# A change to a kernel

A Trainium2 kernel in raw Bass. Each change is traced through the code before it is run; then its result is given, and at the end why.

## The inputs

The reference program's inputs, by name, type and shape:

~~~text
x: float32 [4, 256, 128]
ctx_1024: float32 [4, 1601, 128]
fside_BxSxS2_0: float32 [4, 256, 1601]
mask_Bx1x1xS2_ff0: float32 [4, 1, 1, 1601]
L0_attn_Wqkv: float32 [384, 128]
L0_attn_Wo: float32 [128, 128]
L0_xattn_Wq: float32 [4, 128, 16, 64]
L0_xattn_Wk: float32 [4, 128, 16, 64]
L0_xattn_Wv: float32 [4, 128, 16, 64]
L0_xattn_Wo: float32 [4, 16, 64, 128]
L0_xattn_Wth: float32 [4, 1, 32]
L0_xattn_bth: float32 [4, 32]
L0_xattn_Wto: float32 [4, 32, 1]
L0_xattn_bto: float32 [4, 1]
L0_xattn_Wf1: float32 [4, 128, 512]
L0_xattn_bf1: float32 [4, 512]
L0_xattn_Wf2: float32 [4, 512, 128]
L0_xattn_bf2: float32 [4, 128]
L0_ffn_Wg: float32 [8, 128]
L0_ffn_W1: float32 [8, 256, 128]
L0_ffn_W2: float32 [8, 128, 256]
L0_ffn_W3: float32 [8, 256, 128]
~~~

## The kernel

This version passes the check below. Parts that the changes do not touch are left out, as marked.

~~~python
from contextlib import ExitStack
import concourse.bass as bass
from concourse import mybir
F32 = mybir.dt.float32
F32R = mybir.dt.float32r
ALU = mybir.AluOpType
ACT = mybir.ActivationFunctionType
P = 128
B, S, D, T = 4, 256, 128, 1601
FT = S // P
L, HEADS, HD, HID = 4, 16, 64, 32
STEPS = L * B
PAIRS = HEADS // 2
UNITS = HEADS * FT
TT = -(-T // P)
LAST = T - (TT - 1) * P
TE = T + T % 2
TG = 4
CUT = 1024
FILT, FB = 512, 4
SH, SHD, GH = 16, 8, 4
SG = SH // GH
E, EH, CAP = 8, 256, 128
TOK = B * S
TILES = TOK // P
BIG = 3.0e38
START = ["XN1", "Q0", "QK0"]
OPENING = [(None, "VO", "Q"), (None, "QK0"), ("PV",), ("PV",)]
MIDDLE = [("PV", "VO", "Q"), ("PV", "QK"), ("PV", "OT"), ("PV", "Y")]
FINAL = [("PV", "VO"), ("PV", "XN1"), ("PV", "OT", "Q"), ("PV", "Y", "QK")]
SECOND = [("PV", "VO", "Q", "XN2"), ("PV", "QK", "H0"), ("PV", "OT", "H1"), ("PV", "Y", "Y2", "Y3")]
def flat(kind):
    return [name for slot in kind for name in slot if name]
AHEAD = 2
PER_PAIR = len(flat(MIDDLE))
OPENED = len(START) + len(flat(OPENING)) + PER_PAIR
AT_FINAL = PER_PAIR * (PAIRS - 1 - AHEAD)
AT_FIRST = AT_FINAL + len(flat(FINAL))
AT_SECOND = AT_FIRST + PER_PAIR
TASKS = AT_SECOND + len(flat(SECOND))
assert TASKS % 2 == 0
NORMS = 2
CHAIN_SA = 3 + 4
CHAIN_STEP = 2 * 4 + 1
def task_number(s, local):
    return OPENED + s * TASKS + local
def opening(emit):
    first = len(START)
    emit(0, 0, 0, OPENING, first, first % 2, first - 1)
    second = first + len(flat(OPENING))
    emit(0, 1, 1, MIDDLE, second, second % 2, first + flat(OPENING).index("QK0"))
def turn_of(s, emit, each_j):
    def one(step, p, parity, kind, local, odd, qk_local):
        emit(step, p, parity, kind, task_number(s, local), (OPENED + odd) % 2, task_number(s, qk_local))
    qk = flat(MIDDLE).index("QK")
    with each_j(0, (PAIRS - 1 - AHEAD) // 2) as j:
        for half in range(2):
            one(s, 2 * j + AHEAD + half, half, MIDDLE, 2 * PER_PAIR * j + PER_PAIR * half, PER_PAIR * half,
                2 * PER_PAIR * j + PER_PAIR * (half - 1) + qk)
    one(s, PAIRS - 2, 0, MIDDLE, AT_FINAL - PER_PAIR, AT_FINAL - PER_PAIR, AT_FINAL - 2 * PER_PAIR + qk)
    one(s, PAIRS - 1, 1, FINAL, AT_FINAL, AT_FINAL, AT_FINAL - PER_PAIR + qk)
    one(s + 1, 0, 0, MIDDLE, AT_FIRST, AT_FIRST, AT_FINAL + flat(FINAL).index("QK"))
    one(s + 1, 1, 1, SECOND, AT_SECOND, AT_SECOND, AT_FIRST + qk)
def pair_of(name, p, parity):
    if name in ("Q", "QK", "QK0"):
        return p + 1, 1 - parity
    if name in ("OT", "Y"):
        return p - 1, 1 - parity
    return p, parity
def weights_row(s, p):
    step, pair = (s, p) if p < PAIRS else (s + 1, p - PAIRS)
    return (step // B * PAIRS + pair) % (L * PAIRS)
def build(nc, d):
    with ExitStack() as ctx:
        def sb(name, shape):
            return ctx.enter_context(nc.sbuf_tensor(name, shape, F32))
        def sem(name):
            return ctx.enter_context(nc.semaphore(name))
        psum = ctx.enter_context(nc.psum_tensor("banks", [P, 8, 512], F32))
# ... lines 80 to 84 left out
        xs = sb("xs", [P, B, FT, D])
        x_sa = sb("x_sa", [P, B, FT, D])
        dist = sb("dist", [P, 2, FT, T])
# ... lines 88 to 90 left out
        nb_cur = sb("nb_cur", [P, FT, T])
        ctxT = sb("ctxT", [P, 2, 2, TE])
        ctxT_in = sb("ctxT_in", [P, T])
        prob = sb("prob", [P, 2, T])
        probT = sb("probT", [P, 2, TT, P])
        ctxN = sb("ctxN", [P, 2, TT, P])
# ... lines 97 to 102 left out
        xcur = sb("xcur", [P, FT, D])
# ... lines 104 to 113 left out
        OT = sb("OT", [P, 4, P])
# ... lines 115 to 120 left out
        def sems(*names):
            return [sem(n) for n in names]
        (const_ld, coef_ld, x_ld, xT_ld, out_st) = sems("const_ld", "coef_ld", "x_ld", "xT_ld", "out_st")
        (dist_ld, gate_ld, sa_ri, mo_n, carried) = sems("dist_ld", "gate_ld", "sa_ri", "mo_n", "carried")
# ... lines 125 to 135 left out
         sa_pv, sa_on, sa_oT, sa_oTc, sa_y) = sems(
            "sa_qkv", "sa_rope", "sa_turned", "sa_qkT", "sa_qm", "sa_scores", "sa_scored", "sa_exp", "sa_pT",
            "sa_pTc", "sa_pv", "sa_on", "sa_oT", "sa_oTc", "sa_y")
        (mo_x, mo_xT, mo_xTc, mo_sc, mo_scc, mo_max, mo_e, mo_w, mo_wT, mo_wTc, mo_h, mo_sil, mo_g, mo_y,
         mo_acc, out_ready) = sems(
            "mo_x", "mo_xT", "mo_xTc", "mo_sc", "mo_scc", "mo_max", "mo_e", "mo_w", "mo_wT", "mo_wTc", "mo_h",
            "mo_sil", "mo_g", "mo_y", "mo_acc", "out_ready")
        flatD1 = dist[:, 1].rearrange("p a b -> p (a b)")
        cos = flatD1[:, 0:4 * D].rearrange("p (a b) -> p a b", a=FT)
        sin = flatD1[:, 4 * D:8 * D].rearrange("p (a b) -> p a b", a=FT)
        wqkvT = flatD1[:, 8 * D:11 * D]
        woT = flatD1[:, 11 * D:12 * D]
        cmask = flatD1[:, 12 * D:15 * D]
        sa_x = flatD1[:, 15 * D:17 * D].rearrange("p (a b) -> p a b", a=FT)
        sa_xT = flatD1[:, 17 * D:19 * D]
        hmask = sb("hmask", [P, SH])
        flatT = probT[:, :, :, :].rearrange("p a b c -> p (a b c)")
        flatV = ctxN[:, 0].rearrange("p a b -> p (a b)")
        qkr = flatT[:, 0:512].rearrange("p (a b) -> p a b", a=2)
        rot1 = flatT[:, 512:1024].rearrange("p (a b) -> p a b", a=2)
        rot2 = flatT[:, 1024:1536].rearrange("p (a b) -> p a b", a=2)
        v_sa = flatT[:, 1536:1792].rearrange("p (a b) -> p a b", a=2)
        qkT = flatT[:, 1792:2304].rearrange("p (a b) -> p a b", a=2)
        o_sa = flatT[:, 2304:2560].rearrange("p (a b) -> p a b", a=2)
        oT_sa = flatT[:, 2560:2816]
        qm = flatV[:, 0:1024].rearrange("p (a b) -> p a b", a=GH)
        flatP = prob[:, :, :].rearrange("p a b -> p (a b)")
        s_sa = flatP[:, 0:1536].rearrange("p (a b) -> p a b", a=GH)
        pT_sa = flatP[:, 1536:3072].rearrange("p (a b) -> p a b", a=GH)
        nm_sa = sb("nm_sa", [P, 2, GH])
        rs_sa = sb("rs_sa", [P, 2, GH])
        ri_sa = sb("ri_sa", [P, 2, GH])
        flatR = relu[:, :, :, :].rearrange("p a b c -> p (a b c)")
        flatD = dist[:, :, :, :].rearrange("p a b c -> p (a b c)")
# ... lines 170 to 185 left out
        sm8 = sb("sm8", [E, 4])
        tick = sb("tick", [P, 1])
        wT = sb("wT", [P, TILES, E])
        x_tiles = d["x"].rearrange("b (t p) d -> b p t d", p=P)
        f_tiles = d["fside"].rearrange("b (t p) k -> b p t k", p=P)
        def tiles_of(g):
            return range(4 * g, min(4 * g + 4, TT))
        def rows_of(t):
            return P if t < TT - 1 else LAST
        block = ctx.enter_context(nc.Block())
        def apart(eng):
            eng.sem_inc(carried, 1)
        @block.sync
        def _(sp):
# ... lines 200 to 202 left out
            sp.sem_inc(on_done, 4)
            sp.sem_inc(mm_copied, 2)
            sp.sem_inc(term_done, 2)
            for dst, name in ((ident[:], "ident"), (wqkvT, "wqkvT"), (woT, "woT"), (hmask[:], "hmask"),
                              (cmask, "cmask"), (cos, "cos"), (sin, "sin")):
                sp.dma_start(dst, d[name]).then_inc(const_ld, 16)
            for dst, name in ((coef[:, 0], "wth"), (coef[:, 1], "bth"), (negc[:], "wto"), (nbto[:], "bto")):
                sp.dma_start(dst, d[name].to_broadcast(dst.shape)).then_inc(coef_ld, 16)
            sp.dma_start(maskb[:], d["mask"][0].to_broadcast([P, T])).then_inc(mask_ld, 16)
            sp.dma_start(dist[:, 0], f_tiles[0]).then_inc(dist_ld, 16)
            sp.wait_ge(nmask_done, 1)
            sp.dma_start(maskb[:], d["mask"][1].to_broadcast([P, T])).then_inc(mask_ld, 16)
            with sp.Fori(0, B) as b:
                sp.dma_start(sa_xT, d["xT"][b]).then_inc(xT_ld, 16)
                sp.dma_start(sa_x, x_tiles[b]).then_inc(x_ld, 16)
                sp.wait_ge(x_written, b + 1)
                apart(sp)
            sp.wait_ge(dist_ld, 16)
            sp.dma_start(dist[:, 1], f_tiles[1]).then_inc(dist_ld, 16)
            for p in range(2):
                sp.dma_start(wpair[:, p], d["wpair"][p]).then_inc(w_ld[p], 16)
            def load_ctxT(s):
                sp.dma_start(ctxT_in[:], d["ctxT"][s % B]).then_inc(ctxT_ld, 16)
            def load_ctxN(s, parity):
                rows = d["ctx"][s % B]
                whole = (TT - 1) * P
                sp.dma_start(ctxN[:, parity, 0:TT - 1], rows[0:whole].rearrange("(t p) d -> p t d", p=P)
                             ).then_inc(ctxN_ld, 16)
                sp.dma_start(ctxN[0:LAST, parity, TT - 1], rows[whole:T]).then_inc(ctxN_ld, 16)
            def load_ffn(s):
                layer = s // B % L
                for dst, name in ((wf1, "wf1"), (wf2, "wf2"), (bf1, "bf1")):
                    sp.dma_start(dst[:], d[name][layer]).then_inc(ffn_ld, 16)
                sp.dma_start(bf2[:], d["bf2"][layer].to_broadcast([P, D])).then_inc(ffn_ld, 16)
            def load_weights(s, p, number, half):
                sp.wait_ge(mm, number + 1)
                apart(sp)
                sp.dma_start(wpair[:, half], d["wpair"][weights_row(s, p)]).then_inc(w_ld[half], 16)
            load_ctxT(0)
            load_ctxN(0, 0)
            load_ffn(0)
            sp.wait_ge(term_done, HID + 3)
            sp.dma_start(maskb[:], d["mask"][2 % B].to_broadcast([P, T])).then_inc(mask_ld, 16)
            load_weights(0, 2, len(START) + flat(OPENING).index("VO"), 0)
            load_weights(0, 3, OPENED - PER_PAIR + flat(MIDDLE).index("VO"), 1)
            with sp.Fori(0, STEPS) as s:
                starts = [PER_PAIR * i for i in range(PAIRS - AHEAD)] + [AT_FIRST, AT_SECOND]
                for i, at in enumerate(starts):
# ... lines 251 to 260 left out
                    elif i == 2:
                        sp.wait_ge(relu_done, HID * (s + 1))
                        apart(sp)
                        sp.dma_start(dist[:, s % 2], f_tiles[(s + 2) % B]).then_inc(dist_ld, 16)
                    elif at == AT_FIRST:
                        sp.wait_ge(term_done, HID * (s + 2) + 3)
                        apart(sp)
                        sp.dma_start(maskb[:], d["mask"][(s + 3) % B].to_broadcast([P, T])).then_inc(mask_ld, 16)
# ... lines 269 to 288 left out
        def _(pool):
            nc.gpsimd.memset(ctxT[:, :, :, T:TE], 0.0)
            nc.gpsimd.memset(half[:], 0.5).then_inc(half_set, 1)
            pool.wait_ge(half_set, 1)
            def root(n, width):
                pool.wait_ge(var_ready, n + 1)
                nc.gpsimd.tensor_tensor(sd[:, 0:width], vv[:, 0:width], half[:, 0:width], ALU.pow
                                        ).then_inc(std_ready, 1)
            def split_ctxT(s, parity):
                high, low = ctxT[:, parity, 0, 0:T], ctxT[:, parity, 1, 0:T]
                pool.wait_ge(ctxT_ld, 16 * (s + 1))
                nc.gpsimd.tensor_copy(high.bitcast(F32R), ctxT_in[:]).then_inc(ctxT_high, 1)
                pool.wait_ge(ctxT_high, s + 1)
                nc.gpsimd.tensor_tensor(low.bitcast(F32R), ctxT_in[:], high, ALU.subtract).then_inc(ctxT_split, 1)
            with pool.Fori(0, B) as n:
                root(n, FT)
            root(B, FT)
            split_ctxT(0, 0)
            with pool.Fori(0, STEPS) as s:
                pool.wait_ge(scores, 2 * UNITS * s + 2)
                split_ctxT(s + 1, (s + 1) % 2)
                for i in range(NORMS):
                    root(B + 1 + NORMS * s + i, FT)
            for n in range(3):
                root(B + 1 + NORMS * STEPS + n, TILES)
        @block.tensor
        def _(pe):
            mat = nc.tensor.matmul
            def turn(out, in_, k=P):
                return nc.tensor.transpose(out, in_, ident[0:k, 0:k])
            pe.wait_ge(const_ld, 16 * 7)
            with pe.Fori(0, B) as b:
                pe.wait_ge(xT_ld, 16 * (b + 1))
                for ft in range(FT):
                    mat(psum[:, 6 + ft, 0:3 * D], sa_xT[:, ft * P:(ft + 1) * P], wqkvT, start=True, stop=True
                        ).then_inc(sa_qkv, 1)
                pe.wait_ge(sa_rope, b + 1)
                for a in range(2):
                    for ft in range(FT):
                        last = turn(psum[:, 6, (2 * a + ft) * P:(2 * a + ft + 1) * P], qkr[:, ft, a * D:(a + 1) * D])
                last.then_inc(sa_turned, 1)
                with pe.Fori(0, SG) as g:
                    group = b * SG + g
                    for h in range(GH):
                        pe.wait_ge(sa_qm, GH * group + h + 1)
                        mat(psum[:, h, 0:P], qm[:, h, 0:P], qkT[:, 1, 0:P], start=True, stop=True)
                        mat(psum[:, h, P:3 * P], qm[:, h, P:2 * P], qkT[:, 1, :], start=True, stop=True
                            ).then_inc(sa_scores, 1)
                    for h in range(GH):
                        pe.wait_ge(sa_exp, GH * group + h + 1)
                        if h >= 2:
                            pe.wait_ge(sa_pTc, GH * group + h - 1)
                        for c in range(3):
                            last = turn(psum[:, 4 + h % 2, c * P:(c + 1) * P], s_sa[:, h, c * P:(c + 1) * P])
                        last.then_inc(sa_pT, 1)
                    pe.wait_ge(sa_pTc, GH * group + GH)
                    for h in range(GH):
                        vs = [v_sa[:, ft, bass.ds(g * (GH * SHD) + h * SHD, SHD)] for ft in range(FT)]
                        o = [psum[:, 7, (a * GH + h) * SHD:(a * GH + h + 1) * SHD] for a in range(2)]
                        mat(o[0], pT_sa[:, h, 0:P], vs[0], start=True, stop=True)
                        mat(o[1], pT_sa[:, h, P:2 * P], vs[0], start=True, stop=False)
                        last = mat(o[1], pT_sa[:, h, 2 * P:3 * P], vs[1], start=False, stop=True)
                    last.then_inc(sa_pv, 1)
                pe.wait_ge(sa_on, (b + 1) * SG)
                for ft in range(FT):
                    last = turn(psum[:, 6, ft * P:(ft + 1) * P], o_sa[:, ft, :])
# ... lines 355 to 357 left out
                    last = mat(psum[:, 7, ft * P:(ft + 1) * P], oT_sa[:, ft * P:(ft + 1) * P], woT,
                               start=True, stop=True)
                last.then_inc(sa_y, 1)
            def task(kind, s, n, bank, p, parity):
                ps = psum[:, bank, :]
                pe.wait_ge(mm_copied, n + (2 if kind in ("Q0", "QK0") else 1))
                if kind[0] == "X":
                    pe.wait_ge(xn_done, 1 if isinstance(s, int) else
                               NORMS * (s + 1) if kind == "XN1" else NORMS * s + 1)
                    for ft in range(FT):
                        last = turn(ps[:, ft * P:(ft + 1) * P], xn[:, ft, :])
                elif kind in ("Q", "Q0"):
                    pe.wait_ge(w_ld[parity], 16 * (s * (PAIRS // 2) + p // 2 + 1))
                    last = mat(ps[:, 0:S], wpair[:, parity, 0, :], xnT[:, 0], start=True, stop=True)
                elif kind in ("QK", "QK0"):
                    last = mat(ps, wpair[:, parity, 1, :], q_sb[:, :, :].rearrange("p h c -> p (h c)"),
                               start=True, stop=True)
                elif kind == "VO":
                    last = mat(ps[:, 0:2 * P], wpair[:, parity, 2, :],
                               wpair[:, parity, 3:5, :].rearrange("p h c -> p (h c)"), start=True, stop=True)
                elif kind == "OT":
                    pe.wait_ge(on_done, 4 + s * UNITS + 4 * (p + 1))
                    for k in range(4):
                        last = turn(ps[:, k * P:(k + 1) * P], On[:, parity, k, :])
                elif kind == "Y":
                    for ft in range(FT):
                        for h in range(2):
                            last = mat(ps[:, ft * P:(ft + 1) * P], OT[:, 2 * h + ft, :], vo[:, parity, h, :],
                                       start=(h == 0), stop=(h == 1))
                elif kind[0] == "H":
                    if kind == "H0":
                        pe.wait_ge(ffn_ld, 16 * 4 * s)
                    for i in range(2):
                        f = 2 * int(kind[1]) + i
                        last = mat(ps[:, i * S:(i + 1) * S], wf1[:, f * P:(f + 1) * P], xnT[:, 1],
                                   start=True, stop=True)
                else:
                    ft = int(kind[1]) - 2
                    for f in range(FB):
                        last = mat(ps[:, 0:P], hT[:, f, ft * P:(ft + 1) * P], wf2[:, f, :],
                                   start=(f == 0), stop=(f == FB - 1))
                last.then_inc(mm, 1)
# ... lines 400 to 413 left out
            def unit_turn(s, u, k, groups):
                n = s * UNITS + u
                for g in groups:
                    if g == 0:
                        pe.wait_ge(exped, n + 1)
                    pe.wait_ge(turn_copied, TG * n + g + 1)
                    for i, t in enumerate(tiles_of(g)):
                        m = rows_of(t)
                        last = turn(psum[0:m, 4 + g % 2, i * P:(i + 1) * P], prob[:, k % 2, t * P:t * P + m])
                    last.then_inc(turned, 1)
            def unit_pv(s, u, k, number, bank, of_step):
                n = s * UNITS + u
                pe.wait_ge(turn_copied, TG * (n + 1) + 2)
                pe.wait_ge(mm_copied, number + 1)
                for t in range(TT):
                    m = rows_of(t)
                    last = mat(psum[:, bank, 0:P], probT[0:m, k % 2, t, :], ctxN[0:m, of_step, t, :],
                               start=(t == 0), stop=(t == TT - 1))
                last.then_inc(mm, 1)
# ... lines 433 to 498 left out
        @block.scalar
        def _(act):
            fun = nc.scalar.activation
            def bias_relu(n, buf, slot, first):
                act.wait_ge(term_done, n + 1)
                fun(relu[:, buf], slot, ACT.Relu, bias=coef[:, 1, bass.ds(n, 1)],
                    scale=coef[:, 0, bass.ds(n, 1)]).then_inc(relu_done, 1)
            act.wait_ge(coef_ld, 16 * 4)
            act.wait_ge(dist_ld, 16)
            with act.Fori(0, B * SG) as group:
                for h in range(GH):
                    for a in range(2):
                        act.wait_ge(sa_scored, 2 * GH * group + 2 * h + a + 1)
                        part = s_sa[:, h, 0:P] if a == 0 else s_sa[:, h, P:3 * P]
                        last = fun(part, part, ACT.Exp, scale=-1.0, bias=nm_sa[:, a, h:h + 1],
                                   accum_out=rs_sa[:, a, h:h + 1])
                    last.then_inc(sa_exp, 1)
                for i in range(2):
                    bias_relu(2 * group + i, i, dist[:, 0], False)
                for h in range(GH):
                    act.wait_ge(sa_pT, GH * group + h + 1)
                    fun(pT_sa[:, h, :], psum[:, 4 + h % 2, 0:3 * P], ACT.Copy).then_inc(sa_pTc, 1)
            def unit_exp(s, u, k):
                n = s * UNITS + u
                act.wait_ge(scored, 2 * n + 4)
                fun(prob[:, k % 2, :], prob[:, k % 2, :], ACT.Exp, scale=-1.0, bias=nm[:, k:k + 1],
                    accum_out=rsum[:, k:k + 1]).then_inc(exped, 1)
            def unit_copy(s, u, k, groups):
                n = s * UNITS + u
                for g in groups:
                    act.wait_ge(turned, TG * (n + 2) + g + 1)
                    if g == 0:
                        act.wait_ge(on_done, n + 3)
                    ts = tiles_of(g)
                    m = rows_of(ts[-1])
                    fun(probT[0:m, k % 2, ts[0]:ts[-1] + 1, :],
                        psum[0:m, 4 + g % 2, 0:len(ts) * P].rearrange("p (t q) -> p t q", q=P), ACT.Copy
                        ).then_inc(turn_copied, 1)
            def pair(s, p, parity, kind, base, odd, qk_task):
                if isinstance(p, int) and p == 0:
                    act.wait_ge(dist_ld, 16 * (s + 2))
                for k in range(4):
                    u = 4 * p + k
                    turned_before = kind is not OPENING or k >= 1
                    bias_relu((s + 1) * HID + u, k % 2, dist[:, (s + 1) % 2], False)
                    if turned_before:
                        unit_copy(s, u - 1, (k - 1) % 4, (0, 1))
                    unit_exp(s, u, k)
                    if turned_before:
                        unit_copy(s, u - 1, (k - 1) % 4, (2, 3))
            opening(pair)
            with act.Fori(0, STEPS) as s:
                turn_of(s, pair, act.Fori)
            act.wait_ge(mo_max, 1)
            fun(ex8, sc8, ACT.Exp, bias=sm8[:, 0:1]).then_inc(mo_e, 1)
            for i in range(4 * E):
                act.wait_ge(mo_h, i + 1)
                if i >= 2:
                    act.wait_ge(mo_g, i - 1)
                fun(sil[:, i % 2, 0:512], psum[:, 2 * (i % 2), :], ACT.Silu).then_inc(mo_sil, 1)
        @block.vector
        def _(dve):
            v = nc.vector
            chain = {"base": 0, "n": 0}
            def link(ins):
                chain["n"] += 1
                ins.then_inc(dve_chain, 1)
                dve.wait_ge(dve_chain, chain["base"] + chain["n"])
            def norm(n, src, width, before, after, out, done):
                for t in range(width):
                    last = v.bn_stats(bn[:, t, :], src(t))
                link(last)
                apart(dve)
                for t in range(width):
                    last = v.bn_aggr(mv[:, t, :], bn[:, t, :])
                link(last)
                v.tensor_scalar(vv[:, 0:width], mv[:, 0:width, 1], before, None, ALU.add).then_inc(var_ready, 1)
                dve.wait_ge(std_ready, n + 1)
                link(v.tensor_scalar(rs[:, 0:width], sd[:, 0:width], after, None, ALU.add))
                link(v.reciprocal(rs[:, 0:width], rs[:, 0:width]))
                for t in range(width):
                    last = v.tensor_scalar(out(t), src(t), mv[:, t, 0:1], rs[:, t:t + 1], ALU.subtract, ALU.mult)
                last.then_inc(done, 1)
            def bias_term(n, buf, first, tiles=range(FT), out=nb_next):
                if 0 in tiles:
                    dve.wait_ge(relu_done, n + 1)
                    dve.wait_ge(term_done, n + 2)
                for ft in tiles:
                    start = maskb[:, :] if first else nb_next[:, ft, :]
                    last = v.scalar_tensor_tensor(out=out[:, ft, :], in0=relu[:, buf, ft, :],
                                                  scalar=negc[:, bass.ds(n, 1)], in1=start,
                                                  op0=ALU.mult, op1=ALU.add)
                if FT - 1 in tiles:
                    last.then_inc(term_done, 1)
# ... lines 593 to 599 left out
            last.then_inc(nmask_done, 1)
            dve.wait_ge(nmask_done, 1)
            dve.wait_ge(const_ld, 16 * 7)
            setup = chain["n"]
            with dve.Fori(0, B) as b:
                chain["base"], chain["n"] = setup + b * CHAIN_SA, 0
                dve.wait_ge(sa_qkv, FT * (b + 1))
                for ft in range(FT):
                    ps = psum[:, 6 + ft, 0:2 * D]
                    v.tensor_tensor(rot1[:, ft, :], ps, cos[:, ft, :], ALU.mult)
                    two = [x.rearrange("p (i two) -> p i two", two=2) for x in (rot2[:, ft, :], ps, sin[:, ft, :])]
                    for a in range(2):
                        last = v.tensor_tensor(two[0][:, :, a], two[1][:, :, 1 - a], two[2][:, :, a], ALU.mult)
                    v.tensor_copy(v_sa[:, ft, :], psum[:, 6 + ft, 2 * D:3 * D])
                link(last)
                v.tensor_tensor(qkr, rot1, rot2, ALU.add).then_inc(sa_rope, 1)
                dve.wait_ge(sa_turned, b + 1)
                link(v.tensor_copy(qkT, psum[:, 6, :].rearrange("p (a c) -> p a c", a=2)))
                apart(dve)
                with dve.Fori(0, SG) as g:
                    group = b * SG + g
                    for h in range(GH):
                        v.tensor_scalar(qm[:, h, :], qkT[:, 0, :], hmask[:, bass.ds(g * GH + h, 1)], None, ALU.mult
                                        ).then_inc(sa_qm, 1)
                    for h in range(GH):
                        dve.wait_ge(sa_scores, GH * group + h + 1)
                        for a, (lo, hi) in enumerate(((0, P), (P, 3 * P))):
                            apart(dve)
                            v.tensor_tensor_reduce(out=s_sa[:, h, lo:hi], in0=psum[:, h, lo:hi],
                                                   in1=cmask[:, lo:hi], scale=1.0, scalar=BIG, op0=ALU.add,
                                                   op1=ALU.min, accum_out=nm_sa[:, a, h:h + 1]).then_inc(sa_scored, 1)
                    for i in range(2):
                        bias_term(2 * group + i, i, False)
                    dve.wait_ge(sa_pv, group + 1)
                    v.reciprocal(ri_sa[:], rs_sa[:]).then_inc(sa_ri, 1)
                    dve.wait_ge(sa_ri, group + 1)
                    v.tensor_tensor(o_sa[:, :, bass.ds(g * GH * SHD, GH * SHD)].rearrange("p a (h c) -> p a h c", c=SHD),
                                    psum[:, 7, 0:2 * GH * SHD].rearrange("p (a h c) -> p a h c", a=2, c=SHD),
                                    ri_sa[:].rearrange("p a (h o) -> p a h o", o=1).to_broadcast([P, 2, GH, SHD]),
                                    ALU.mult).then_inc(sa_on, 1)
                dve.wait_ge(sa_oT, b + 1)
                v.tensor_copy(oT_sa, psum[:, 6, 0:S]).then_inc(sa_oTc, 1)
                dve.wait_ge(sa_y, b + 1)
                dve.wait_ge(x_ld, 16 * (b + 1))
                link(v.tensor_tensor(xcur[:], sa_x, psum[:, 7, 0:S].rearrange("p (a c) -> p a c", a=2), ALU.add))
                norm(b, lambda t: xcur[:, t, :], FT, 1e-5, 0.0, lambda t: xs[:, b, t, :], x_written)
                chain_sa = chain["n"]
            assert chain_sa == CHAIN_SA, chain_sa
            after_sa = setup + B * CHAIN_SA
            def copy(kind, s, n, bank, p, parity):
                ps = psum[:, bank, :]
                dve.wait_ge(mm, n + 1)
                if kind[0] == "X":
                    last = v.tensor_copy(xnT[:, int(kind == "XN2")], ps[:, 0:S])
                elif kind in ("Q", "Q0"):
                    for h in range(2):
                        k = slice(h * HD, (h + 1) * HD)
                        last = v.tensor_scalar(q_sb[k, h, :], ps[k, 0:S], -float(HD) ** -0.5, None, ALU.mult)
                elif kind in ("QK", "QK0"):
                    high, low = (qk_sb[:, parity, i].rearrange("p h c -> p (h c)") for i in range(2))
                    v.tensor_copy(high.bitcast(F32R), ps).then_inc(qk_high, 1)
                    dve.wait_ge(qk_high, s * PAIRS + p + 1)
                    last = v.tensor_tensor(low.bitcast(F32R), ps, high, ALU.subtract)
                elif kind == "VO":
                    last = v.tensor_copy(vo[:, parity], ps[:, 0:2 * P].rearrange("p (h c) -> p h c", h=2))
                elif kind == "OT":
                    last = v.tensor_copy(OT[:], ps.rearrange("p (k c) -> p k c", k=4))
                elif kind == "Y":
                    before = xs[:, s % B] if isinstance(p, int) and p == 0 else xcur[:]
                    last = v.tensor_tensor(xcur[:], before, ps[:, 0:S].rearrange("p (a c) -> p a c", a=2), ALU.add)
                elif kind in ("Y2", "Y3"):
                    ft = int(kind[1]) - 2
                    last = v.tensor_tensor(xs[:, (s + B - 1) % B, ft], xmid[:, ft], ps[:, 0:P], ALU.add)
                elif kind[0] == "H":
                    for i in range(2):
                        f = 2 * int(kind[1]) + i
                        last = v.tensor_scalar(hT[:, f, :], ps[:, i * S:(i + 1) * S], bf1[:, f:f + 1], 0.0,
                                               ALU.add, ALU.max)
                last.then_inc(mm_copied, 1)
                if kind == "Y3":
                    v.memset(tick[:], 0.0).then_inc(x_written, 1)
            def unit_add(s, u, k):
                n = s * UNITS + u
                dve.wait_ge(turned, TG * (n + 1))
                for c, (lo, hi) in enumerate(((0, CUT), (CUT, T))):
# ... lines 685 to 688 left out
                    v.tensor_tensor_reduce(
                        out=prob[:, k % 2, lo:hi],
                        in0=psum[:, 2 * c:2 * c + 2, :].rearrange("p a b -> p (a b)")[:, 0:hi - lo],
                        in1=nb_cur[:, k % 2, lo:hi], scale=1.0, scalar=BIG if c == 0 else nmA[:, k:k + 1],
                        op0=ALU.add, op1=ALU.min, accum_out=(nmA if c == 0 else nm)[:, k:k + 1]).then_inc(scored, 1)
            def unit_norm(s, u, k, number, bank, parity):
                n = s * UNITS + u
                dve.wait_ge(mm, number + 1)
                v.reciprocal(rinv[:, k:k + 1], rsum[:, k:k + 1]).then_inc(rinv_done, 1)
                dve.wait_ge(rinv_done, n + 1)
                v.tensor_scalar(On[:, parity, k, :], psum[:, bank, 0:P], rinv[:, k:k + 1], None, ALU.mult
                                ).then_inc(mm_copied, 1)
                v.memset(tick[:], 0.0).then_inc(on_done, 1)
            def negate_mask(s):
                dve.wait_ge(term_done, HID * s + 2)
                dve.wait_ge(mask_ld, 16 * (s + 1))
                v.tensor_scalar(maskb[:], maskb[:], -1.0, nbto[:, bass.ds(s, 1)], ALU.mult, ALU.add
                                ).then_inc(nmask_done, 1)
                dve.wait_ge(nmask_done, s + 1)
# ... lines 708 to 783 left out
            def gate(i):
                hh, c = i // 2 % 2, i % 2
                dve.wait_ge(mo_sil, i + 1)
                if i >= 4 and i % 4 == 0:
                    dve.wait_ge(mo_y, 2 * (i // 4))
                v.tensor_tensor(gat[:, hh, c * 512:(c + 1) * 512], sil[:, i % 2, 0:512],
                                psum[:, 2 * (i % 2) + 1, :], ALU.mult).then_inc(mo_g, 1)
# ... lines 791 to 808 left out
def kernel(**inputs):
# ... lines 810 to 812 left out
    def f(name):
        return np.ascontiguousarray(inputs[name])
# ... lines 815 to 828 left out
    sign = np.tile(np.array([-1.0, 1.0], np.float32), SHD // 2)
    wide = lambda a: np.tile(a.astype(np.float32), (1, 2 * SH)).reshape(FT, P, 2 * D).transpose(1, 0, 2)
    upper = np.where(np.arange(P)[None, :] > np.arange(P)[:, None], 1e30, 0.0).astype(np.float32)
    cmask = np.concatenate([upper, np.zeros((P, P), np.float32), upper], axis=1)
    hmask = np.where(np.arange(P)[:, None] // SHD == np.arange(SH)[None, :], -float(SHD) ** -0.5, 0.0)
# ... lines 834 to 851 left out
    d = {n: nc.dram_tensor("in_" + n, a.shape, F32, kind="ExternalInput").ap() for n, a in arrays.items()}
    d["out"] = nc.dram_tensor("out", (B, S, D), F32, kind="ExternalOutput").ap()
# ... lines 854 to 856 left out
~~~

## The check

Each version is built for the chip and then run in the instruction-level simulator with its race detector on. The run must end, and the outputs must be finite and agree with the reference within bounds. A version can fail by a data race, a semaphore race, a deadlock, NaN or inf, wrong values, a read of memory that it has not written, or a refusal by the build. The simulator fills memory that was never written with NaN and refuses most reads of bytes that still belong to an earlier tile. The race detector takes semaphore waits and drains, with what follows from them, as order. Queue order serves between TensorE's matmuls and transposes, except in the row-tile case below; on another engine it does not order a compute instruction's write after an earlier compute instruction's read, whatever the distance. It also counts as data races, when nothing orders them, two engines on one PSUM bank and 32-partition quadrant, reads included; two matmuls from different row tiles of one tiling mode into one bank and quadrant; and two Pool instructions in which different Q7 cores both read or both write the same 16 partitions, the cores being counted from each operand's start partition. A wait on an engine's compute instruction covers its earlier compute instructions. Most reads of SBUF or PSUM bytes last written under another tensor's name are refused, padding included.

## Change 1, to the kernel above

~~~diff
--- before.py
+++ after.py
@@ -39,6 +39,7 @@
 AT_SECOND = AT_FIRST + PER_PAIR
 TASKS = AT_SECOND + len(flat(SECOND))
 assert TASKS % 2 == 0
+FIRST_BATCH = 0
 NORMS = 2
 CHAIN_SA = 3 + 4
 CHAIN_STEP = 2 * 4 + 1
@@ -136,6 +137,7 @@
          sa_pv, sa_on, sa_oT, sa_oTc, sa_y) = sems(
             "sa_qkv", "sa_rope", "sa_turned", "sa_qkT", "sa_qm", "sa_scores", "sa_scored", "sa_exp", "sa_pT",
             "sa_pTc", "sa_pv", "sa_on", "sa_oT", "sa_oTc", "sa_y")
+        sa_added = sem("sa_added")
         (mo_x, mo_xT, mo_xTc, mo_sc, mo_scc, mo_max, mo_e, mo_w, mo_wT, mo_wTc, mo_h, mo_sil, mo_g, mo_y,
          mo_acc, out_ready) = sems(
             "mo_x", "mo_xT", "mo_xTc", "mo_sc", "mo_scc", "mo_max", "mo_e", "mo_w", "mo_wT", "mo_wTc", "mo_h",
@@ -146,24 +148,22 @@
         wqkvT = flatD1[:, 8 * D:11 * D]
         woT = flatD1[:, 11 * D:12 * D]
         cmask = flatD1[:, 12 * D:15 * D]
-        sa_x = flatD1[:, 15 * D:17 * D].rearrange("p (a b) -> p a b", a=FT)
-        sa_xT = flatD1[:, 17 * D:19 * D]
+        sa_xT = flatD1[:, 15 * D:17 * D]
         hmask = sb("hmask", [P, SH])
         flatT = probT[:, :, :, :].rearrange("p a b c -> p (a b c)")
-        flatV = ctxN[:, 0].rearrange("p a b -> p (a b)")
+        flatV = ctxN[:, :, :, :].rearrange("p i a b -> p (i a b)")
         qkr = flatT[:, 0:512].rearrange("p (a b) -> p a b", a=2)
         rot1 = flatT[:, 512:1024].rearrange("p (a b) -> p a b", a=2)
         rot2 = flatT[:, 1024:1536].rearrange("p (a b) -> p a b", a=2)
-        v_sa = flatT[:, 1536:1792].rearrange("p (a b) -> p a b", a=2)
-        qkT = flatT[:, 1792:2304].rearrange("p (a b) -> p a b", a=2)
-        o_sa = flatT[:, 2304:2560].rearrange("p (a b) -> p a b", a=2)
-        oT_sa = flatT[:, 2560:2816]
-        qm = flatV[:, 0:1024].rearrange("p (a b) -> p a b", a=GH)
-        flatP = prob[:, :, :].rearrange("p a b -> p (a b)")
-        s_sa = flatP[:, 0:1536].rearrange("p (a b) -> p a b", a=GH)
-        pT_sa = flatP[:, 1536:3072].rearrange("p (a b) -> p a b", a=GH)
-        nm_sa = sb("nm_sa", [P, 2, GH])
-        rs_sa = sb("rs_sa", [P, 2, GH])
+        qkT = flatT[:, 1536:2048].rearrange("p (a b) -> p a b", a=2)
+        o_sa = flatT[:, 2048:2304].rearrange("p (a b) -> p a b", a=2)
+        oT_sa = flatT[:, 2304:2560]
+        v_sa = flatT[:, 2560:3072].rearrange("p (i a b) -> p i a b", i=2, a=FT)
+        qm = flatV[:, 0:2048].rearrange("p (i a b) -> p i a b", i=2, a=GH)
+        s_sa = prob[:, :, 0:1536].rearrange("p i (a b) -> p i a b", a=GH)
+        pT_sa = nb_cur[:, 0, 0:1536].rearrange("p (a b) -> p a b", a=GH)
+        nm_sa = sb("nm_sa", [P, 2, 2, GH])
+        rs_sa = sb("rs_sa", [P, 2, 2, GH])
         ri_sa = sb("ri_sa", [P, 2, GH])
         flatR = relu[:, :, :, :].rearrange("p a b c -> p (a b c)")
         flatD = dist[:, :, :, :].rearrange("p a b c -> p (a b c)")
@@ -186,7 +186,7 @@
         sm8 = sb("sm8", [E, 4])
         tick = sb("tick", [P, 1])
         wT = sb("wT", [P, TILES, E])
-        x_tiles = d["x"].rearrange("b (t p) d -> b p t d", p=P)
+        x_tiles = d["x"].rearrange("b (t p) d -> p b t d", p=P)
         f_tiles = d["fside"].rearrange("b (t p) k -> b p t k", p=P)
         def tiles_of(g):
             return range(4 * g, min(4 * g + 4, TT))
@@ -203,20 +203,22 @@
             sp.sem_inc(on_done, 4)
             sp.sem_inc(mm_copied, 2)
             sp.sem_inc(term_done, 2)
+            sp.sem_inc(sa_added, 1)
             for dst, name in ((ident[:], "ident"), (wqkvT, "wqkvT"), (woT, "woT"), (hmask[:], "hmask"),
                               (cmask, "cmask"), (cos, "cos"), (sin, "sin")):
                 sp.dma_start(dst, d[name]).then_inc(const_ld, 16)
             for dst, name in ((coef[:, 0], "wth"), (coef[:, 1], "bth"), (negc[:], "wto"), (nbto[:], "bto")):
                 sp.dma_start(dst, d[name].to_broadcast(dst.shape)).then_inc(coef_ld, 16)
+            sp.dma_start(xs[:], x_tiles).then_inc(x_ld, 16)
             sp.dma_start(maskb[:], d["mask"][0].to_broadcast([P, T])).then_inc(mask_ld, 16)
             sp.dma_start(dist[:, 0], f_tiles[0]).then_inc(dist_ld, 16)
             sp.wait_ge(nmask_done, 1)
             sp.dma_start(maskb[:], d["mask"][1].to_broadcast([P, T])).then_inc(mask_ld, 16)
-            with sp.Fori(0, B) as b:
+            for b in range(B):
+                if b >= 1:
+                    sp.wait_ge(sa_qkv, FT * b)
                 sp.dma_start(sa_xT, d["xT"][b]).then_inc(xT_ld, 16)
-                sp.dma_start(sa_x, x_tiles[b]).then_inc(x_ld, 16)
-                sp.wait_ge(x_written, b + 1)
-                apart(sp)
+            sp.wait_ge(x_written, B)
             sp.wait_ge(dist_ld, 16)
             sp.dma_start(dist[:, 1], f_tiles[1]).then_inc(dist_ld, 16)
             for p in range(2):
@@ -317,38 +319,56 @@
             def turn(out, in_, k=P):
                 return nc.tensor.transpose(out, in_, ident[0:k, 0:k])
             pe.wait_ge(const_ld, 16 * 7)
-            with pe.Fori(0, B) as b:
+            def sa_project(b):
                 pe.wait_ge(xT_ld, 16 * (b + 1))
+                if b is not FIRST_BATCH:
+                    pe.wait_ge(sa_scored, 2 * GH * SG * b)
                 for ft in range(FT):
-                    mat(psum[:, 6 + ft, 0:3 * D], sa_xT[:, ft * P:(ft + 1) * P], wqkvT, start=True, stop=True
+                    mat(psum[:, ft, 0:3 * D], sa_xT[:, ft * P:(ft + 1) * P], wqkvT, start=True, stop=True
                         ).then_inc(sa_qkv, 1)
+            def sa_turn(b):
                 pe.wait_ge(sa_rope, b + 1)
                 for a in range(2):
                     for ft in range(FT):
-                        last = turn(psum[:, 6, (2 * a + ft) * P:(2 * a + ft + 1) * P], qkr[:, ft, a * D:(a + 1) * D])
+                        last = turn(psum[:, 2, (2 * a + ft) * P:(2 * a + ft + 1) * P], qkr[:, ft, a * D:(a + 1) * D])
                 last.then_inc(sa_turned, 1)
-                with pe.Fori(0, SG) as g:
-                    group = b * SG + g
-                    for h in range(GH):
-                        pe.wait_ge(sa_qm, GH * group + h + 1)
-                        mat(psum[:, h, 0:P], qm[:, h, 0:P], qkT[:, 1, 0:P], start=True, stop=True)
-                        mat(psum[:, h, P:3 * P], qm[:, h, P:2 * P], qkT[:, 1, :], start=True, stop=True
-                            ).then_inc(sa_scores, 1)
-                    for h in range(GH):
-                        pe.wait_ge(sa_exp, GH * group + h + 1)
-                        if h >= 2:
-                            pe.wait_ge(sa_pTc, GH * group + h - 1)
-                        for c in range(3):
-                            last = turn(psum[:, 4 + h % 2, c * P:(c + 1) * P], s_sa[:, h, c * P:(c + 1) * P])
-                        last.then_inc(sa_pT, 1)
-                    pe.wait_ge(sa_pTc, GH * group + GH)
-                    for h in range(GH):
-                        vs = [v_sa[:, ft, bass.ds(g * (GH * SHD) + h * SHD, SHD)] for ft in range(FT)]
-                        o = [psum[:, 7, (a * GH + h) * SHD:(a * GH + h + 1) * SHD] for a in range(2)]
-                        mat(o[0], pT_sa[:, h, 0:P], vs[0], start=True, stop=True)
-                        mat(o[1], pT_sa[:, h, P:2 * P], vs[0], start=True, stop=False)
-                        last = mat(o[1], pT_sa[:, h, 2 * P:3 * P], vs[1], start=False, stop=True)
-                    last.then_inc(sa_pv, 1)
+            def sa_head_scores(b, g):
+                for h in range(GH):
+                    pe.wait_ge(sa_qm, GH * (b * SG + g) + h + 1)
+                    mat(psum[:, h, 0:P], qm[:, g % 2, h, 0:P], qkT[:, 1, 0:P], start=True, stop=True)
+                    mat(psum[:, h, P:3 * P], qm[:, g % 2, h, P:2 * P], qkT[:, 1, :], start=True, stop=True
+                        ).then_inc(sa_scores, 1)
+            def sa_outputs(b, g):
+                group = b * SG + g
+                for h in range(GH):
+                    pe.wait_ge(sa_exp, GH * group + h + 1)
+                    if h >= 2:
+                        pe.wait_ge(sa_pTc, GH * group + h - 1)
+                    for c in range(3):
+                        last = turn(psum[:, 4 + h % 2, c * P:(c + 1) * P], s_sa[:, g % 2, h, c * P:(c + 1) * P])
+                    last.then_inc(sa_pT, 1)
+                pe.wait_ge(sa_pTc, GH * group + GH)
+                if g == 0:
+                    pe.wait_ge(sa_added, b + 1)
+                else:
+                    pe.wait_ge(sa_on, group)
+                for h in range(GH):
+                    vs = [v_sa[:, b % 2, ft, (g * GH + h) * SHD:(g * GH + h + 1) * SHD] for ft in range(FT)]
+                    o = [psum[:, 7, (a * GH + h) * SHD:(a * GH + h + 1) * SHD] for a in range(2)]
+                    mat(o[0], pT_sa[:, h, 0:P], vs[0], start=True, stop=True)
+                    mat(o[1], pT_sa[:, h, P:2 * P], vs[0], start=True, stop=False)
+                    last = mat(o[1], pT_sa[:, h, 2 * P:3 * P], vs[1], start=False, stop=True)
+                last.then_inc(sa_pv, 1)
+            def sa_batch(b, more):
+                for g in range(SG):
+                    if g < SG - 1:
+                        sa_head_scores(b, g + 1)
+                    elif more:
+                        sa_project(b + 1)
+                    sa_outputs(b, g)
+                if more:
+                    sa_turn(b + 1)
+                    sa_head_scores(b + 1, 0)
                 pe.wait_ge(sa_on, (b + 1) * SG)
                 for ft in range(FT):
                     last = turn(psum[:, 6, ft * P:(ft + 1) * P], o_sa[:, ft, :])
@@ -358,6 +378,12 @@
                     last = mat(psum[:, 7, ft * P:(ft + 1) * P], oT_sa[:, ft * P:(ft + 1) * P], woT,
                                start=True, stop=True)
                 last.then_inc(sa_y, 1)
+            sa_project(FIRST_BATCH)
+            sa_turn(FIRST_BATCH)
+            sa_head_scores(FIRST_BATCH, 0)
+            with pe.Fori(0, B - 1) as b:
+                sa_batch(b, True)
+            sa_batch(B - 1, False)
             def task(kind, s, n, bank, p, parity):
                 ps = psum[:, bank, :]
                 pe.wait_ge(mm_copied, n + (2 if kind in ("Q0", "QK0") else 1))
@@ -499,25 +525,36 @@
         @block.scalar
         def _(act):
             fun = nc.scalar.activation
-            def bias_relu(n, buf, slot, first):
+            def bias_relu(n, buf, slot):
                 act.wait_ge(term_done, n + 1)
                 fun(relu[:, buf], slot, ACT.Relu, bias=coef[:, 1, bass.ds(n, 1)],
                     scale=coef[:, 0, bass.ds(n, 1)]).then_inc(relu_done, 1)
             act.wait_ge(coef_ld, 16 * 4)
             act.wait_ge(dist_ld, 16)
-            with act.Fori(0, B * SG) as group:
+            def sa_exps(b, g):
                 for h in range(GH):
                     for a in range(2):
-                        act.wait_ge(sa_scored, 2 * GH * group + 2 * h + a + 1)
-                        part = s_sa[:, h, 0:P] if a == 0 else s_sa[:, h, P:3 * P]
-                        last = fun(part, part, ACT.Exp, scale=-1.0, bias=nm_sa[:, a, h:h + 1],
-                                   accum_out=rs_sa[:, a, h:h + 1])
+                        act.wait_ge(sa_scored, 2 * GH * (b * SG + g) + 2 * h + a + 1)
+                        part = s_sa[:, g % 2, h, 0:P] if a == 0 else s_sa[:, g % 2, h, P:3 * P]
+                        last = fun(part, part, ACT.Exp, scale=-1.0, bias=nm_sa[:, g % 2, a, h:h + 1],
+                                   accum_out=rs_sa[:, g % 2, a, h:h + 1])
                     last.then_inc(sa_exp, 1)
-                for i in range(2):
-                    bias_relu(2 * group + i, i, dist[:, 0], False)
-                for h in range(GH):
-                    act.wait_ge(sa_pT, GH * group + h + 1)
-                    fun(pT_sa[:, h, :], psum[:, 4 + h % 2, 0:3 * P], ACT.Copy).then_inc(sa_pTc, 1)
+            def sa_batch(b, more):
+                for g in range(SG):
+                    group = b * SG + g
+                    if g < SG - 1:
+                        sa_exps(b, g + 1)
+                    for h in range(GH):
+                        act.wait_ge(sa_pT, GH * group + h + 1)
+                        fun(pT_sa[:, h, :], psum[:, 4 + h % 2, 0:3 * P], ACT.Copy).then_inc(sa_pTc, 1)
+                    bias_relu(2 * group, 0, dist[:, 0])
+                    if g == SG - 1 and more:
+                        sa_exps(b + 1, 0)
+                    bias_relu(2 * group + 1, 1, dist[:, 0])
+            sa_exps(FIRST_BATCH, 0)
+            with act.Fori(0, B - 1) as b:
+                sa_batch(b, True)
+            sa_batch(B - 1, False)
             def unit_exp(s, u, k):
                 n = s * UNITS + u
                 act.wait_ge(scored, 2 * n + 4)
@@ -540,7 +577,7 @@
                 for k in range(4):
                     u = 4 * p + k
                     turned_before = kind is not OPENING or k >= 1
-                    bias_relu((s + 1) * HID + u, k % 2, dist[:, (s + 1) % 2], False)
+                    bias_relu((s + 1) * HID + u, k % 2, dist[:, (s + 1) % 2])
                     if turned_before:
                         unit_copy(s, u - 1, (k - 1) % 4, (0, 1))
                     unit_exp(s, u, k)
@@ -600,52 +637,75 @@
             last.then_inc(nmask_done, 1)
             dve.wait_ge(nmask_done, 1)
             dve.wait_ge(const_ld, 16 * 7)
-            setup = chain["n"]
-            with dve.Fori(0, B) as b:
-                chain["base"], chain["n"] = setup + b * CHAIN_SA, 0
+            def sa_rotate(b):
                 dve.wait_ge(sa_qkv, FT * (b + 1))
                 for ft in range(FT):
-                    ps = psum[:, 6 + ft, 0:2 * D]
+                    ps = psum[:, ft, 0:2 * D]
                     v.tensor_tensor(rot1[:, ft, :], ps, cos[:, ft, :], ALU.mult)
                     two = [x.rearrange("p (i two) -> p i two", two=2) for x in (rot2[:, ft, :], ps, sin[:, ft, :])]
                     for a in range(2):
                         last = v.tensor_tensor(two[0][:, :, a], two[1][:, :, 1 - a], two[2][:, :, a], ALU.mult)
-                    v.tensor_copy(v_sa[:, ft, :], psum[:, 6 + ft, 2 * D:3 * D])
+                    v.tensor_copy(v_sa[:, b % 2, ft, :], psum[:, ft, 2 * D:3 * D])
                 link(last)
                 v.tensor_tensor(qkr, rot1, rot2, ALU.add).then_inc(sa_rope, 1)
+            def sa_mask_queries(g):
+                for h in range(GH):
+                    v.tensor_scalar(qm[:, g % 2, h, :], qkT[:, 0, :], hmask[:, g * GH + h:g * GH + h + 1], None,
+                                    ALU.mult).then_inc(sa_qm, 1)
+            def sa_mask_scores(b, g):
+                for h in range(GH):
+                    dve.wait_ge(sa_scores, GH * (b * SG + g) + h + 1)
+                    for a, (lo, hi) in enumerate(((0, P), (P, 3 * P))):
+                        apart(dve)
+                        v.tensor_tensor_reduce(out=s_sa[:, g % 2, h, lo:hi], in0=psum[:, h, lo:hi],
+                                               in1=cmask[:, lo:hi], scale=1.0, scalar=BIG, op0=ALU.add,
+                                               op1=ALU.min, accum_out=nm_sa[:, g % 2, a, h:h + 1]
+                                               ).then_inc(sa_scored, 1)
+            def sa_first_group(b):
                 dve.wait_ge(sa_turned, b + 1)
-                link(v.tensor_copy(qkT, psum[:, 6, :].rearrange("p (a c) -> p a c", a=2)))
-                apart(dve)
-                with dve.Fori(0, SG) as g:
+                link(v.tensor_copy(qkT, psum[:, 2, :].rearrange("p (a c) -> p a c", a=2)))
+                sa_mask_queries(0)
+                sa_mask_scores(b, 0)
+                sa_mask_queries(1)
+            def sa_batch(b, more):
+                chain["base"], chain["n"] = after_front + b * CHAIN_SA, 0
+                for g in range(SG):
                     group = b * SG + g
-                    for h in range(GH):
-                        v.tensor_scalar(qm[:, h, :], qkT[:, 0, :], hmask[:, bass.ds(g * GH + h, 1)], None, ALU.mult
-                                        ).then_inc(sa_qm, 1)
-                    for h in range(GH):
-                        dve.wait_ge(sa_scores, GH * group + h + 1)
-                        for a, (lo, hi) in enumerate(((0, P), (P, 3 * P))):
-                            apart(dve)
-                            v.tensor_tensor_reduce(out=s_sa[:, h, lo:hi], in0=psum[:, h, lo:hi],
-                                                   in1=cmask[:, lo:hi], scale=1.0, scalar=BIG, op0=ALU.add,
-                                                   op1=ALU.min, accum_out=nm_sa[:, a, h:h + 1]).then_inc(sa_scored, 1)
-                    for i in range(2):
-                        bias_term(2 * group + i, i, False)
+                    if g < SG - 1:
+                        sa_mask_scores(b, g + 1)
+                        if g < SG - 2:
+                            sa_mask_queries(g + 2)
+                    elif more:
+                        sa_rotate(b + 1)
+                    bias_term(2 * group, 0, False)
+                    if g < SG - 1:
+                        bias_term(2 * group + 1, 1, False)
                     dve.wait_ge(sa_pv, group + 1)
-                    v.reciprocal(ri_sa[:], rs_sa[:]).then_inc(sa_ri, 1)
+                    v.reciprocal(ri_sa[:], rs_sa[:, g % 2]).then_inc(sa_ri, 1)
                     dve.wait_ge(sa_ri, group + 1)
-                    v.tensor_tensor(o_sa[:, :, bass.ds(g * GH * SHD, GH * SHD)].rearrange("p a (h c) -> p a h c", c=SHD),
+                    v.tensor_tensor(o_sa[:, :, g * GH * SHD:(g + 1) * GH * SHD].rearrange("p a (h c) -> p a h c", c=SHD),
                                     psum[:, 7, 0:2 * GH * SHD].rearrange("p (a h c) -> p a h c", a=2, c=SHD),
                                     ri_sa[:].rearrange("p a (h o) -> p a h o", o=1).to_broadcast([P, 2, GH, SHD]),
                                     ALU.mult).then_inc(sa_on, 1)
+                if more:
+                    sa_first_group(b + 1)
                 dve.wait_ge(sa_oT, b + 1)
                 v.tensor_copy(oT_sa, psum[:, 6, 0:S]).then_inc(sa_oTc, 1)
+                bias_term(2 * (b + 1) * SG - 1, 1, False)
                 dve.wait_ge(sa_y, b + 1)
-                dve.wait_ge(x_ld, 16 * (b + 1))
-                link(v.tensor_tensor(xcur[:], sa_x, psum[:, 7, 0:S].rearrange("p (a c) -> p a c", a=2), ALU.add))
+                dve.wait_ge(x_ld, 16)
+                link(v.tensor_tensor(xcur[:], xs[:, b], psum[:, 7, 0:S].rearrange("p (a c) -> p a c", a=2), ALU.add))
+                v.memset(tick[:], 0.0).then_inc(sa_added, 1)
                 norm(b, lambda t: xcur[:, t, :], FT, 1e-5, 0.0, lambda t: xs[:, b, t, :], x_written)
+            sa_rotate(FIRST_BATCH)
+            sa_first_group(FIRST_BATCH)
+            after_front = chain["n"]
+            with dve.Fori(0, B - 1) as b:
+                sa_batch(b, True)
                 chain_sa = chain["n"]
             assert chain_sa == CHAIN_SA, chain_sa
-            after_sa = setup + B * CHAIN_SA
+            sa_batch(B - 1, False)
+            after_sa = chain["base"] + chain["n"]
             def copy(kind, s, n, bank, p, parity):
                 ps = psum[:, bank, :]
                 dve.wait_ge(mm, n + 1)
~~~

### Trace

1. Hunks in order.
- `FIRST_BATCH = 0`, and one semaphore `sa_added`.
- Views: `sa_x` goes and `sa_xT` moves to 15D:17D. `v_sa`, `qm`, `s_sa`, `nm_sa` and `rs_sa` get two slots. `qm` spans both halves of `ctxN`, `s_sa` uses both halves of `prob`, and `pT_sa` moves to `nb_cur[:, 0]`.
- `x_tiles` becomes "p b t d".
- Sync: `sa_added` is preset to 1, one DMA fills `xs`, the xT loads are paced by `sa_qkv`, and then `x_written` B is awaited.
- Tensor: projections use banks 0 and 1, the q/k turn uses bank 2, and work is pipelined by one group and one batch.
- Scalar: exps run one group ahead, and `bias_relu` loses an argument.
- Vector: the same pipeline. The last term of a batch moves to its tail, and the chain accounting changes.

2. View extents. `flatT` has 2·13·128 = 3328 columns and `v_sa` ends at 3072. `qm` ends at 2048 of 3328. `s_sa` takes 1536 of 1601 columns, as does `pT_sa`. `sa_xT` ends at 2176 of 3202 and starts where `cmask` ends (1920). No two overlap. `nm_sa` and `rs_sa` grow by 64 bytes together, so no space sum is needed.

3. Does anyone read `xs` before it is written? The add reads `xs[:, b]` after `dve.wait_ge(x_ld, 16)`. One DMA adds 16 to `x_ld`, and the Trainium skill's page on DMA says the full 16 means all data landed. With S = 2P, the shapes [P,B,FT,D] match. `norm` then writes `xs[:, b, t]`, but only after `link` has waited for the add.

4. xT pacing. Load 0 is free. Load 1 waits for `sa_qkv` 2 (both matmuls of batch 0), and load 3 waits for 6. `xT_ld` 16(b+1) cannot be met early, because load b+1 needs the projection that already waited for load b. `dist[:, 1]` is refilled after `x_written` 4. That increment is the last Vector norm of batch 3, later than all `cmask`, `cos` and `sin` reads, and later than `sa_y`, which closes the `woT` reads.

5. Vector chain. The front has two links (rotate, qkT), so `after_front` = setup + 2. A looped batch has rotate, qkT, xcur and four in `norm`: 7 = `CHAIN_SA`. The last batch has 5. The total is setup + 2 + 21 + 5 = setup + 28, the old total.

6. Banks 0 to 3. Group 0 scores of batch 0 wait for `sa_qm` 1..4, issued after the linked qkT copy out of bank 2. `sa_rope` was incremented after the Vector reads of banks 0 and 1, so `sa_turn` and later writes are behind them. Group 1 waits for `sa_qm` 5..8, and `sa_mask_queries(1)` follows `sa_mask_scores(b, 0)`, so bank h has been read. Group g+2 queries likewise follow mask_scores(g+1). `sa_project(1)` waits for `sa_scored` 2·4·4·1 = 32, all reads of batch 0; for batch 3 it is 96. Bank 2 is safe in `sa_turn(b+1)` by the same wait.

7. Banks 4 to 7. Turns for h = 0, 1 of a new group come after `sa_pTc` GH·group+GH of the former one. Is bank 7 overwritten while Vector adds y? At g = 0 PE waits `sa_added` b+1: value 1 is the preset for b = 0, and value 2 for b = 1 needs batch 0's memset, which follows the linked add. For g > 0, `sa_on` group closes it. The y matmul follows `sa_on` 4(b+1). Batch 0's Vector increment cannot race with the wait for 1, since it comes after `sa_y`, which PE issues after that wait. Bank 6 is next written in batch b+1, after that batch's pv matmuls, whose g = 0 wait on `sa_added` is also behind the oT copy.

8. Slot reuse. `qm` slot g%2 is rewritten after Vector waited `sa_scores` of group g+1, issued after group g's reads. `s_sa` and `nm_sa` slot (g+1)%2 is rewritten by mask_scores(g+1), after Vector awaited `sa_pv` of group g−1 and `sa_ri`. Scalar's accumulator write follows `sa_scored` of that later work, so it is behind the reciprocal. Across the batch edge, slot 0 was last used by group 2 and slot 1 by group 3, both behind `sa_pv`. `v_sa[(b+1)%2]` was last read in batch b−1, whose `sa_pv` waits are past. `pT_sa` is rewritten after `sa_pT`, issued after the previous group's pv.

9. Same-engine writes after reads, where a removed wait matters. `xcur` was protected through sync's `x_written` wait and the next `x_ld`, and that path is gone. Does anything now order add(b+1) after `norm(b)`'s reads? mask_scores(b+1, 1) increments `sa_scored` after those reads. Scalar waits for it, PE waits `sa_exp`, and Vector waits `sa_pv` of that group before add(b+1). A wait on an engine's compute instruction covers its earlier compute instructions, so the order exists. The same path serves `bn`, `mv`, `rs` and `tick`. `ri_sa` at g > 0 is ordered by `sa_on` then `sa_pv`, at g = 0 by `sa_added` then `sa_pv`. `qkT` is rewritten after all score matmuls, which waited on the qm writes. `rot1` and `rot2` are behind `sa_turned`.

10. Bias pipeline. Terms run 0..31. In group 3 the second term is 2(b+1)SG−1 = 8b+7 = 2·group+1, so none is lost. Relu n waits term n−2 (preset 2), and term n waits relu n and term n−1. At b = 0: relu 6, exps(1, 0), relu 7. Vector: term 6, `sa_pv` 4, first_group(1), `sa_oT`, term 7.

11. Is there a cycle at the edge? exps(1, 0) needs mask_scores(1, 0), which needs `sa_turned` 2 and the scores. PE issues these after sa_outputs(0, 3), which needs only exps already made and pT copies that precede exps(1, 0) on Scalar. `sa_rope` 2 comes from rotate(1), before term 6. Vector then reaches `sa_oT` after PE's `sa_on` 4. In trip (1, 0), exps(1, 1) needs Vector to pass the tail, where relu 7 precedes it on Scalar and the norm needs only Pool's `std_ready`. In the last batch `more` is False, and both ends of each skipped exchange are gone.

12. Dropped `apart` after qkT: the loop that followed is gone too, and static `hmask` slices follow. Dynamic `xs[:, b]` resembles the `xs[:, s % B]` operand. `b is not FIRST_BATCH` is true for a loop expression and skipped only for the front call.

13. Handover. `ctxN` loads follow `x_written` 4. `prob` and `nb_cur` are whole-tensor names, so no alias changes name. The first writer of `nb_cur` after the self-attention is in left-out lines. Every printed self-attention term writes `nb_next`, and Vector has waited for the last `sa_pv`, so a Vector write afterwards is ordered. Apart from Scalar's `pT_sa` copies, no other engine's printed code writes it.

14. Weighing. No fault is found. The riskiest new access is the rewrite of `xcur`, with the old sync path removed. It is closed by `dve.wait_ge(sa_pv, group + 1)`, reached through `sa_scored` and `sa_exp`. Bank 7 is closed by `pe.wait_ge(sa_added, b + 1)`. The forecast is a pass, with a residue for the left-out lines.

Verdict before the run: it passes the check (chance of passing: 88 in 100).

### Result

The version passed the check.

## Why change 1 passed

A near version deadlocked:

~~~text
DeadlockException: Deadlock detected!
simulate(): machine quiescent with 16 timeline(s) still parked — deadlock:
  Core 0: DVE waits for ACT, ACT waits for DVE.
  The program has branches, so an instruction said to be still to come may never run.
  Core 0: DVE is stuck at I-6265 (RegisterAlu, just before kernel.py:625): relu_done (Sem140) is 6 and must be >= 7. ACT I-4285 (Activation, kernel.py:530) adds 1 on each pass of its loop, and ACT is stuck in that loop at I-4495; 47 more instructions would add to it.
[cut]
~~~

From that version to this one:

~~~diff
--- before.py
+++ after.py
@@ -548,8 +548,8 @@
                         act.wait_ge(sa_pT, GH * group + h + 1)
                         fun(pT_sa[:, h, :], psum[:, 4 + h % 2, 0:3 * P], ACT.Copy).then_inc(sa_pTc, 1)
+                    bias_relu(2 * group, 0, dist[:, 0])
                     if g == SG - 1 and more:
                         sa_exps(b + 1, 0)
-                    for i in range(2):
-                        bias_relu(2 * group + i, i, dist[:, 0])
+                    bias_relu(2 * group + 1, 1, dist[:, 0])
             sa_exps(FIRST_BATCH, 0)
             with act.Fori(0, B - 1) as b:
~~~

The tightest place is the batch edge on Scalar. In the last group, Vector runs `bias_term(2 * group, 0, False)` before `sa_first_group(b + 1)`, and only the latter produces the scores that `sa_exps(b + 1, 0)` awaits. For b = 0, group = 3, term 6 waits `relu_done` 7, while `sa_exps(1, 0)` first waits `sa_scored` 2·4·4 + 1 = 33. `bias_relu(2 * group, 0, dist[:, 0])` therefore has to stand before `sa_exps(b + 1, 0)`. Here it does: relu 6 needs only `term_done` 7, the preset 2 plus terms 0 to 4. Term 7 comes after `sa_first_group(1)` on Vector, so `bias_relu(2 * group + 1, 1, dist[:, 0])` may follow the exps.

The near version kept both relus in a loop after the exps. Its message fits: `relu_done` is 6 and must be >= 7, with DVE waiting for ACT and ACT for DVE. The message does not name ACT's semaphore in the part printed; `sa_scored` is likely. The rule comes from the code: each of these queues meets its waits in program order, so a producer behind a wait for work that stands, on its consumer's queue, behind the wait for that producer never runs.

On a chip. No chip run of this version is shown, and a pass in the simulator leaves that open.

The trace in hindsight. The forecast was right. Step 10 decided it, with "relu 6, exps(1, 0), relu 7" against Vector's "term 6, `sa_pv` 4, first_group(1)". Step 11 asked about a cycle at the edge but never named the `relu_done` 7 wait that the order serves, and step 14 ranked `xcur` as the riskiest place instead. Step 11 says too much with "needs only": `sa_outputs(0, 3)` also waits `sa_on` 3, which Vector gives in group 2, before term 6, so no cycle comes of it. The recount holds: 28 chain links, `sa_scored` 32 and 96, terms 0 to 31. Step 13 leaves the first writer of `nb_cur` to unprinted lines, and step 12 rests partly on resemblance to `xs[:, s % B]`. The pass settles both for the checker.

To carry over. When work for the next loop trip is hoisted ahead on one engine, list for both engines the order of waits and increments at the trip's edge. Check that every result the partner needs before producing the hoisted input is issued before the hoisted wait.
